# A change to a kernel

A Trainium2 kernel in raw Bass. Each change is traced through the code before it is run; then its result is given, and at the end why.

## The inputs

The reference program's inputs, by name, type and shape:

~~~text
L0_attn_hidden_states: float32 [8, 512, 256]
L0_attn_w_kv_d: float32 [256, 32]
L0_attn_w_q_d: float32 [256, 32]
L0_attn_w_k_u: float32 [32, 128]
L0_attn_w_q_u: float32 [32, 128]
L0_attn_w_v_u: float32 [32, 256]
L0_attn_w_rope_k: float32 [256, 128]
L0_attn_w_rope_q: float32 [32, 128]
L0_attn_w_o: float32 [256, 256]
L0_ffn_Wa: float32 [256, 768]
L0_ffn_Wp: float32 [256, 256]
L0_ffn_w_std: float32 [16]
L0_ffn_w_rec: float32 [16]
L1_attn_Wq: float32 [256, 2048]
L1_attn_Wk: float32 [256, 2048]
L1_attn_Wv: float32 [256, 2048]
L1_attn_Wo: float32 [2048, 256]
L1_attn_betas: float32 [1, 16, 1, 128]
L1_ffn_ln_gamma: float32 [256]
L1_ffn_ln_beta: float32 [256]
L1_ffn_spline_bases: float32 [64, 4, 16]
L1_ffn_spline_slopes: float32 [64, 4, 16]
L1_ffn_output_scale: float32 [64]
~~~

## The kernel

This version passes the check below. Parts that the changes do not touch are left out, as marked.

~~~python
import math
from contextlib import ExitStack
import numpy as np
import concourse.bass as bass
from concourse import mybir
F32 = mybir.dt.float32
BF16 = mybir.dt.bfloat16
ALU = mybir.AluOpType
ACT = mybir.ActivationFunctionType
AXX = mybir.AxisListType.X
P = 128
B, S, HID = 8, 512, 256
NBLK = S // P
KC = HID // P
H, HD = 16, 16
HH = HD // 2
# ... lines 17 to 19 left out
GH = 4
# ... lines 21 to 30 left out
DK = 128
SEG = 64
NSEG = S // SEG
NTILE, SLICE, GRID, PER_CLUSTER = 64, 4, 16, 8
NCLUSTER = NTILE // PER_CLUSTER
def shape_constants(phase):
# ... lines 37 to 54 left out
    half = HH // 2
# ... lines 56 to 73 left out
def wait_apart(eng, sem, value, seen):
    eng.wait_ge(sem, value)
    eng.sem_inc(seen, 1)
# ... lines 77 to 79 left out
    def sb(self, name, shape, dt=F32):
        return self.ctx.enter_context(self.nc.sbuf_tensor(name, shape, dt))
    def sem(self, name):
        return self.ctx.enter_context(self.nc.semaphore(name))
class Chain:
    def __init__(self, eng, sem):
        self.eng, self.sem, self.n = eng, sem, 0
    def __call__(self, ins):
        self.n += 1
        ins.then_inc(self.sem, 1)
        self.eng.wait_ge(self.sem, self.n)
PAR = 2
def upto(turn, p, per, c):
    return turn * (PAR * per) + (p * per + c)
def early(turn, p=0):
# ... lines 95 to 114 left out
def log_sigmoid(dve, nc, e, y, step, log_ready, turn, p):
    dve.wait_ge(step, upto(turn, p, N_SIG, 3))
    nc.vector.scalar_tensor_tensor(e, y, 0.0, e, ALU.min, ALU.subtract).then_inc(log_ready, 1)
# ... lines 118 to 120 left out
def load_layer0(nc, sc, w, cst, col, A):
    with ExitStack() as ctx:
# ... lines 123 to 162 left out
        def _(dve):
# ... lines 164 to 174 left out
            half = HH // 2
# ... lines 176 to 205 left out
def project_layer0(nc, ps, seen, w, cst, col, A, parts_dram, v_dram):
    with ExitStack() as ctx:
# ... lines 208 to 222 left out
        x_in = t.sem("x_in")
        stat_ready, var_ready, eps_added, rstd_ready = (t.sem(n) for n in ("stat_ready", "var_ready", "eps_added", "rstd_ready"))
        xn_ready, xt_psum, xt_ready = t.sem("xn_ready"), t.sem("xt_psum"), t.sem("xt_ready")
        d_psum, d_ready = t.sem("d_psum"), t.sem("d_ready")
        ffn_psum, ffn_full = t.sem("ffn_psum"), t.sem("ffn_full")
        rope_psum, rope_terms, rope_full = t.sem("rope_psum"), t.sem("rope_terms"), t.sem("rope_full")
        v_psum, v_ready = t.sem("v_psum"), t.sem("v_ready")
# ... lines 230 to 232 left out
        preset = t.sem("p_preset")
# ... lines 234 to 236 left out
        def _(sp):
            def load(turn, p):
                sp.dma_start(x[:, :, :], tokens(A["x"], turn * PAR + p)).then_inc(x_in, 16)
# ... lines 240 to 243 left out
            def batch(turn, p, last):
# ... lines 245 to 254 left out
                for kind in (ATTN, FFN):
                    sp.wait_ge(v_ready, upto(turn, p, 4, 2 * (kind + 1)))
# ... lines 257 to 259 left out
            for s in stored:
                sp.wait_ge(s, 16 * NPART * NHALF * B)
            for s in v_stored:
                sp.wait_ge(s, 16 * B)
        @block.gpsimd
        def _(pool):
            nc.gpsimd.memset(power[:, :], -0.5).then_inc(preset, 1)
            nc.gpsimd.memset(va[0][:], 1.0)
            nc.gpsimd.memset(va[1][:], 1.0).then_inc(preset, 1)
            pool.wait_ge(preset, 2)
# ... lines 270 to 274 left out
            def batch(turn, p, last):
                if not last:
                    inv_std(turn, p + 1)
                for n, tensor in enumerate(ORDER):
# ... lines 279 to 282 left out
                    nc.gpsimd.tensor_tensor(rest[tensor][:, :, :], full[tensor][:, :, :], part[tensor][:, 0, :, :], ALU.subtract).then_inc(rest_ready, 1)
                    wait_apart(pool, mid_ready, upto(turn, p, 4, n + 1), seen)
                    nc.gpsimd.tensor_tensor(part[tensor][:, 2, :, :], rest[tensor][:, :, :], part[tensor][:, 1, :, :], ALU.subtract).then_inc(lo_ready, 1)
            by_pairs(pool, inv_std, batch)
        @block.scalar
        def _(act):
            act.wait_ge(preset, 2)
            def take_x(turn, p):
                act.wait_ge(xt_psum, upto(turn, p, 1, 1))
                nc.scalar.activation(xT[p % PAR][:, :, :], ps[:, 4:6, :], ACT.Copy).then_inc(xt_ready, 1)
            def take_d(turn, p):
                act.wait_ge(d_psum, upto(turn, p, 1, 1))
                nc.scalar.activation(dT[p % PAR][:, :], ps[0:2 * LAT, 6, :], ACT.Copy).then_inc(d_ready, 1)
# ... lines 296 to 306 left out
            def take_v(turn, p, kind):
                if not (early(turn) and p == 0):
                    act.wait_ge(v_stored[kind], upto(turn, p, 16, 0))
                for j in range(2):
# ... lines 311 to 316 left out
                    done.then_inc(v_ready, 1)
# ... lines 318 to 335 left out
        def _(dve):
            def normalise(turn, p):
                dve.wait_ge(x_in, upto(turn, p, 16, 16))
# ... lines 339 to 350 left out
            def batch(turn, p, last):
                if not last:
                    dve.wait_ge(xt_psum, upto(turn, p, 1, 1))
# ... lines 354 to 365 left out
        def _(pe):
# ... lines 367 to 371 left out
            def turn_x(turn, p):
# ... lines 373 to 376 left out
                last.then_inc(xt_psum, 1)
# ... lines 378 to 393 left out
            def batch(turn, p, last):
                for n, name in enumerate(("q_f", "k_f")):
                    if n:
                        pe.wait_ge(d_ready, upto(turn, p, 1, 1))
# ... lines 398 to 401 left out
                if not (early(turn) and p == 0):
                    pe.wait_ge(v_ready, upto(turn, p, 4, 0))
# ... lines 404 to 424 left out
def attend_layer0(nc, ps, w, cst, col, parts_dram, v_dram, o_dram):
# ... lines 426 to 435 left out
    with ExitStack() as ctx:
# ... lines 437 to 452 left out
        m_step, preset = t.sem("max_step"), t.sem("a_preset")
        block = ctx.enter_context(nc.Block())
        def upto(turn, r, per, c):
            return turn * (NSLOT * per) + (r * per + c)
# ... lines 457 to 475 left out
        def _(sp):
            def load(turn, r):
# ... lines 478 to 481 left out
                for m in (NPART, NPART - 1, NPART - 2):
# ... lines 483 to 485 left out
                    sp.dma_start(ks[slot][row:row + m * HD, :, :].rearrange("p h n -> p (h n)"),
                                 k[one:one + 1, :, heads, :].rearrange("a d h n -> a d (h n)").broadcast_to([m, HD, GH * S])).then_inc(loaded[slot], 16)
# ... lines 488 to 490 left out
            def store(turn, r):
                sp.wait_ge(o_taken, upto(turn, r, 1, 1))
                for h in range(GH):
                    sp.dma_start(o_dram[r % 2][bass.ds(placed(turn, r) * GH + h, 1), :, :].rearrange("a c n -> (a c) n"),
                                 ot[r % 2][h * QUAD:h * QUAD + HD + 1, :]).then_inc(o_stored[r % 2], 16)
            def place_max(turn, r):
                sp.wait_ge(m_copied, upto(turn, r, 1, 1))
                rows = slice(STACK, STACK + MROWS)
                sp.dma_start(qs[r % NSLOT][rows, :, :],
                             turned[r % 2][rows, :].unsqueeze(1).broadcast_to([MROWS, GH, S])).then_inc(m_placed, 16)
# ... lines 501 to 516 left out
        def _(pe):
            pe.wait_ge(preset, 2)
# ... lines 519 to 611 left out
        def _(dve):
            nc.vector.memset(ps[:, 6, :], 0.0).then_inc(preset, 1)
            for n in range(NSLOT):
                last = nc.vector.tensor_copy(
                    ks[n][STACK:STACK + MROWS, :, :],
                    cst[STACK:STACK + MROWS, slice(*col["own_max"])].unsqueeze(2).broadcast_to([MROWS, GH, S]))
            last.then_inc(preset, 1)
            def maxima(turn, r, first=None):
# ... lines 620 to 626 left out
                nc.vector.tensor_tensor(mrest[:, :], negm[:, :], mp[:, :, 0], ALU.subtract).then_inc(m_step, 1)
# ... lines 628 to 630 left out
                nc.vector.tensor_tensor(mp[:, :, 2], mrest[:, :], mp[:, :, 1], ALU.subtract).then_inc(m_split, 1)
            units(dve, maxima)
def tokens(ap, b):
    return ap[bass.ds(b, 1), :, :].rearrange("a (k p) c -> p (a k) c", p=P)
def gate_layer0(nc, ps, seen, w, cst, col, A, o_dram, inv_dram, x1_dram):
    N_LOAD = 4 * KC
    with ExitStack() as ctx:
# ... lines 638 to 645 left out
        loaded, x_in, x1_out = ([t.sem(f"g_{n}{p}") for p in range(PAR)] for n in ("loaded", "x_in", "x1_out"))
        scaled, projected, gated, x1_ready = (t.sem("g_" + n) for n in ("scaled", "projected", "gated", "x1_ready"))
        sig_step, log_ready, by_gate, preset = (t.sem("g_" + n) for n in ("sig_step", "log_ready", "by_gate", "preset"))
        block = ctx.enter_context(nc.Block())
        @block.sync
        def _(sp):
            def load_x(turn, p):
                sp.dma_start(x[p % PAR][:, :, :], tokens(A["x"], turn * PAR + p)).then_inc(x_in[p % PAR], 16)
            def load(turn, p):
                b, q = turn * PAR + p, p % PAR
                for kind in (ATTN, FFN):
                    for c in range(KC):
                        heads = o_dram[kind][bass.ds(b * H + c * (P // HD), P // HD), :, :]
                        sp.dma_start(oT[q][kind][:, c, :], heads[:, 0:HD, :]).then_inc(loaded[q], 16)
                        sp.dma_start(sums[q][kind][:, c, :],
                                     inv_dram[kind][bass.ds(b * H + c * (P // HD), P // HD), :]
                                     .unsqueeze(1).broadcast_to([P // HD, HD, S])).then_inc(loaded[q], 16)
            def store(turn, p):
                sp.wait_ge(x1_ready, upto(turn, p, 1, 1))
                sp.dma_start(tokens(x1_dram, turn * PAR + p), x1[p][:, :, :]).then_inc(x1_out[p], 16)
# ... lines 666 to 674 left out
            with sp.Fori(0, B // PAR - 1) as turn:
                for p in range(PAR):
                    sp.wait_ge(projected, upto(turn, p, 2, 2))
                    load(turn, p + PAR)
                    store(turn, p)
                    load_x(turn, p + PAR)
            for p in range(PAR):
                store(B // PAR - 1, p)
                sp.wait_ge(x1_out[p], B // PAR * 16)
        @block.gpsimd
        def _(pool):
            def scale(turn, p):
                wait_apart(pool, loaded[p % PAR], (turn + p // PAR) * (16 * N_LOAD) + 16 * N_LOAD, seen)
                for kind in (ATTN, FFN):
                    nc.gpsimd.tensor_tensor(oT[p % PAR][kind][:, :, :], oT[p % PAR][kind][:, :, :],
                                            sums[p % PAR][kind][:, :, :], ALU.mult).then_inc(scaled, 1)
            def batch(turn, p, last):
# ... lines 692 to 695 left out
                wait_apart(pool, x_in[p], turn * 16 + 16, seen)
# ... lines 697 to 715 left out
        def _(act):
            act.wait_ge(preset, 1)
# ... lines 718 to 724 left out
        def _(dve):
            nc.vector.memset(one[:, :], 1.0).then_inc(preset, 1)
# ... lines 727 to 729 left out
            def batch(turn, p, last):
# ... lines 731 to 735 left out
                nc.vector.tensor_tensor(g[p][:, :], y_ps, e[p][:, :], ALU.mult).then_inc(by_gate, 1)
                dve.wait_ge(by_gate, upto(turn, p, 1, 1))
                nc.vector.tensor_tensor(g[p][:, :], s_ps, g[p][:, :], ALU.mult).then_inc(gated, 1)
            by_pairs(dve, None, batch)
def recur_layer1(nc, ps, seen, col, A, x1_dram, s1_dram):
    NGRP = 4
    NPAIR = NSEG // 2
    WB = DK + 1
    with ExitStack() as ctx:
        t = Scope(nc, ctx)
        cst = t.sb("cst1", [P, A["consts1"].shape[1]])
        wq, wk, wv = (t.sb("m_" + n, [P, KC, NGRP * GH * DK]) for n in ("wq", "wk", "wv"))
        NJ = NGRP * GH
        wo = t.sb("m_wo", [P, NJ, HID])
        share = t.sb("m_share", [P, 2, NGRP * GH])
        se = t.sb("m_se", [P, NGRP * GH])
        ident_b = t.sb("m_ident_b", [P, P], BF16)
        mask_b = t.sb("m_mask_b", [P, P], BF16)
        xs = t.sb("m_xs", [P, NBLK, HID])
# ... lines 755 to 763 left out
        sg = [[t.sb(f"m_sg{g}{h}", [P, NPAIR, 4, SEG]) for h in range(GH)] for g in range(2)]
        kn = [t.sb(f"m_kn{g}", [P, GH, NPAIR, DK]) for g in range(2)]
        v = [t.sb(f"m_v{g}", [P, NPAIR, GH, DK]) for g in range(2)]
        am = [t.sb(f"m_am{g}", [P, NPAIR, GH, DK]) for g in range(2)]
        at = [t.sb(f"m_at{g}", [P, GH, S]) for g in range(NGRP)]
        pr = t.sb("m_pr", [P, NPAIR, P])
        prT = t.sb("m_prT", [P, S])
# ... lines 771 to 778 stand in the diff
        stat_ready, power_set = t.sem("m_stat_ready"), t.sem("m_power_set")
        x_in, var_ready, eps_added, rstd_ready, xn_ready, xt_psum, xt_ready = (
            t.sem("m_" + n) for n in ("x_in", "var_ready", "eps_added", "rstd_ready", "xn_ready", "xt_psum", "xt_ready"))
        proj_ready, qk_ready, min_ready, exp_ready, sigq_ready, sigk_ready, sigk_placed = (
            t.sem(n) for n in ("proj_ready", "qk_ready", "min_ready", "exp_ready", "sigma_q_ready", "sigma_k_ready", "sigma_k_placed"))
        v_psum, v_ready, kn_psum, kn_ready = (t.sem(n) for n in ("v_psum1", "v_ready1", "kn_psum", "kn_ready"))
# ... lines 785 to 787 left out
        d_ready, rd_ready, tmp_ready, delta_ready, read_done, u_ready, mem_ready = (
            t.sem(n) for n in ("d_ready", "rd_ready", "tmp_ready", "delta_ready", "read_done", "u_ready", "mem_ready"))
        am_psum, at_ready, out_psum, acc_ready, stored = (
            t.sem(n) for n in ("am_psum", "at_ready", "out_psum1", "acc_ready", "s_stored"))
        def group_in(g):
            return 16 * (2 + 3 * (g + 1))
# ... lines 794 to 799 stand in the diff
                self.b, self.g = b + g // NGRP, g % NGRP
                self.par = g % 2
                self._b, self._g = b, g
            def upto(self, per, c):
                return self._b * (NGRP * per) + (self._g * per + c)
# ... lines 805 to 807 left out
            def first(self):
                return isinstance(self._b, int) and self._b == 0 and self._g == 0
        def khalf(s):
            return slice(SEG * (s % 2), SEG * (s % 2) + SEG)
        def qhalf(s):
            return khalf(s + 1)
        def region(lo, hi, part=slice(0, P)):
            return ps[part, 0:2, :].rearrange("p b (h c) -> p (b h) c", h=2)[:, :, lo:hi]
        def windows(turn, last):
            for g in range(NGRP):
                n = Group(turn, g)
                yield n, (None if last and g == NGRP - 1 else Group(turn, g + 1)), (None if n.first else Group(turn, g - 1))
# ... lines 820 to 832 stand in the diff
            sp.dma_start(cst[:, :], A["consts1"]).then_inc(w_in, 16)
            with nc.allow_non_contiguous_dma(reason="2048 words, once"):
                sp.dma_start(share[:, 0, :], A["betas"].rearrange("a h b p -> p (a h b)")).then_inc(w_in, 16)
            for g in range(NGRP):
                cols = slice(g * GH * DK, (g + 1) * GH * DK)
# ... lines 838 to 840 left out
            sp.dma_start(wo[:, :, :], A["Wo"].rearrange("(h p) n -> p h n", p=P)).then_inc(w_in, 16)
            sp.sem_inc(stored, 16)
            def store(b, g):
                sp.wait_ge(acc_ready, b * NGRP + (g + 1))
# ... lines 845 to 857 stand in the diff
            nc.gpsimd.memset(power[:, :], -0.5).then_inc(power_set, 1)
            pool.wait_ge(power_set, 1)
            def inv_std(b):
                wait_apart(pool, var_ready, b + 1, seen)
# ... lines 862 to 864 left out
            def place_keys(m, h):
                wait_apart(pool, sigk_ready, m.upto(GH, h + 1), seen)
                nc.gpsimd.tensor_copy(sg[m.par][h][:, :, 0:4:3, :], sk[:, :].rearrange("p (a b c) -> p a b c", a=NPAIR, b=2)).then_inc(sigk_placed, 1)
            def normalise(m, h):
                pool.wait_ge(rs_ready, m.upto(GH, h + 1))
                p = pr
                nc.gpsimd.tensor_tensor(p[:, :, :], p[:, :, :], prec[:, :].unsqueeze(2).broadcast_to([P, NPAIR, P]), ALU.mult).then_inc(pn_ready, 1)
            def window(n, m, o):
                if n is not None:
                    normalise(n, GH - 1)
                if m is not None:
                    for h in range(GH):
                        place_keys(m, h)
                        if h < GH - 1:
                            normalise(m, h)
                if n is not None and n.g == 1 and not (isinstance(n.b, int) and n.b == B - 1):
                    inv_std(n.b + 1)
            run(pool, lambda: inv_std(0), window)
        @block.tensor
        def _(pe):
# ... lines 885 to 889 left out
            def turn_x(b, first=False):
                pe.wait_ge(xn_ready, b + 1)
                if not first:
                    pe.wait_ge(qk_ready, (b * NGRP) * (2 * GH))
                for c in range(KC):
                    for k in range(NBLK):
                        last = nc.tensor.transpose(ps[:, 2 + c, k * P:(k + 1) * P], xs[:, k, c * P:(c + 1) * P], ident)
                last.then_inc(xt_psum, 1)
            def project(m, h, bank, c):
# ... lines 899 to 901 left out
                if c == 0 and not (m.first and h == 0):
                    pe.wait_ge(qk_ready, m.upto(2 * GH, 2 * h + bank - 3))
                weights = wq if bank == 2 else wk
                last = nc.tensor.matmul(ps[:, bank, :], weights[:, c, m.head(h) * DK:(m.head(h) + 1) * DK], xT[:, c, :],
# ... lines 906 to 908 left out
            def project_v(m, k, bank):
                product(ps[:, bank, :], [(xT[:, c, k * P:(k + 1) * P], wv[:, c, m.g * GH * DK:(m.g + 1) * GH * DK])
                                         for c in range(KC)]).then_inc(v_psum, 1)
            PROJECT_FIRST = ((2, 0), (2, 1), (3, 0))
            def turn_keys(m, h):
                pe.wait_ge(sigk_ready, m.upto(GH, h + 1))
                pe.wait_ge(v_ready, m.upto(NBLK, 2 if h == 0 else NBLK))
# ... lines 916 to 921 left out
            def score(m, h):
                pe.wait_ge(qk_ready, m.upto(2 * GH, 2 * h + 2))
                if not (m.first and h == 0):
                    pe.wait_ge(p_ready, m.upto(GH, h))
                nc.tensor.matmul(ps[:, 6, :].rearrange("p (a c) -> p a c", a=NPAIR), ident_b[:, :],
                                 mask_b[:, :].unsqueeze(1).broadcast_to([P, NPAIR, P]), start=True, stop=False, skip_group_check=True)
                for s in range(NSEG):
                    seg = slice(s * SEG, (s + 1) * SEG)
                    last = nc.tensor.matmul(ps[khalf(s), 6, seg], qT[:, seg], kT[:, seg],
                                            start=False, stop=(s >= NSEG - 2), skip_group_check=True)
                last.then_inc(sc_ready, 1)
            def turn_probs(m, h):
                pe.wait_ge(pn_ready, m.upto(GH, h + 1))
                if not (m.first and h == 0):
# ... lines 936 to 939 left out
            def local(m, h):
                pe.wait_ge(pt_ready, m.upto(GH, h + 1))
                pe.wait_ge(v_ready, m.upto(NBLK, NBLK))
                for p in range(NPAIR):
                    blk = slice(p * P, (p + 1) * P)
# ... lines 945 to 951 stand in the diff
                for h in range(GH):
                    last = nc.tensor.matmul(region(0, WB)[:, h, :], sg[n.par][h][:, s // 2, 2 * (s % 2):2 * (s % 2) + 2, :].rearrange("p a c -> p (a c)"),
                                            mem[:, h, :], start=True, stop=True)
                last.then_inc(d_ready, 1)
            def write_memory(n, s):
# ... lines 957 to 969 stand in the diff
            def emit(o, j):
                if j == 0:
                    pe.wait_ge(w_in, ALL_IN)
                    pe.wait_ge(at_ready, o.upto(GH, GH))
                heads = at[o.g][:, :, :].rearrange("p h (r j) -> p (h r) j", j=NJ)
                for i in range(j * NJ // 2, (j + 1) * NJ // 2):
                    last = nc.tensor.matmul(ps[:, 4, 0:HID], heads[:, :, i], wo[:, i, :], start=(i == 0), stop=(i == NJ - 1))
                if j:
# ... lines 978 to 984 stand in the diff
                            if n is not None:
                                pe.wait_ge(kn_ready, n.upto(GH, GH))
                            if not o.first:
                                pe.wait_ge(acc_ready, o.upto(1, 0))
                        else:
                            if m is not None:
                                pe.wait_ge(v_ready, m.upto(NBLK, 2))
# ... lines 992 to 996 left out
                    if m is not None:
# ... lines 998 to 1000 left out
                        elif s < 4:
                            if o is not None or (s == 1 and n is not None and not n.first):
                                if s == 1:
                                    if o is not None:
# ... lines 1005 to 1009 left out
                            if s == 3:
                                pe.wait_ge(kn_ready, m.upto(GH, 1))
                                pe.wait_ge(v_ready, m.upto(NBLK, 2))
                            project_v(m, s - 1, 4)
                            project_v(m, s, 5)
                    if o is not None and s in (5, 7):
                        if s == 5 and m is not None:
                            pe.wait_ge(v_ready, m.upto(NBLK, NBLK))
                        emit(o, (s - 5) // 2)
                    if n is not None and s < NUPD:
                        write_memory(n, s)
                    if m is not None and s % 2 == 0:
                        project(m, s // 2, 3, KC - 1)
                    if n is not None and s == 0:
                        turn_probs(n, GH - 1)
                    if n is not None and s == 1:
                        local(n, GH - 1)
                    if m is not None and s % 2 == 0 and s:
                        turn_probs(m, s // 2 - 1)
                    if m is not None and s % 2:
# ... lines 1030 to 1033 left out
                if n is not None and n.g == 2 and m is not None and not (isinstance(n.b, int) and n.b == B - 1):
                    turn_x(n.b + 1)
                if n is not None and m is None:
# ... lines 1037 to 1041 left out
            def prologue():
                pe.wait_ge(preset, 2)
                pe.wait_ge(w_in, group_in(0))
                turn_x(0, first=True)
            run(pe, prologue, window)
        @block.scalar
        def _(act):
            def take_x(b):
                act.wait_ge(xt_psum, b + 1)
# ... lines 1051 to 1058 left out
            def take_v(m, k, bank):
                act.wait_ge(v_psum, m.upto(NBLK, k + 1))
                nc.scalar.activation(v[m.par][:, k, :, :].rearrange("p h c -> p (h c)"), ps[:, bank, :], ACT.Copy).then_inc(v_ready, 1)
            def take_keys(m, h):
                act.wait_ge(kn_psum, m.upto(GH, h + 1))
                nc.scalar.activation(kn[m.par][:, h, :, :].rearrange("p a c -> p (a c)"), ps[:, 5, :], ACT.Copy).then_inc(kn_ready, 1)
            def probabilities(m, h):
                act.wait_ge(max_ready, m.upto(GH, h + 1))
                for p in range(NPAIR):
                    last = nc.scalar.activation(pr[:, p, :], ps[:, 6, p * P:(p + 1) * P], ACT.Exp,
                                                bias=negm[:, p:p + 1], scale=float(DK) ** -0.5, accum_out=psum_[:, p:p + 1])
                last.then_inc(p_ready, 1)
            def take_turned_probs(m, h):
                act.wait_ge(pt_psum, m.upto(GH, h + 1))
                nc.scalar.activation(prT[:, :], ps[:, 7, :], ACT.Copy).then_inc(pt_ready, 1)
            def take_local(m, h):
# ... lines 1075 to 1081 stand in the diff
                last.then_inc(read_done, 1)
            def take_out(o):
                act.wait_ge(out_psum, o.upto(1, 1))
                act.wait_ge(stored, o.upto(16 * GH, 16))
# ... lines 1086 to 1092 stand in the diff
                            take_qk(m, s // 2)
                        elif s < 4:
                            take_v(m, s - 1, 4)
                            take_v(m, s, 5)
                    if n is not None and s == 0:
                        take_turned_probs(n, GH - 1)
                    if n is not None and s == 1:
                        take_local(n, GH - 1)
                    if m is not None and s % 2 == 0 and s:
                        take_turned_probs(m, s // 2 - 1)
                    if o is not None and s == NSEG - 1:
                        take_out(o)
                    if m is not None and s % 2:
                        if s > 1:
                            take_local(m, s // 2 - 1)
                        take_keys(m, s // 2)
                        probabilities(m, s // 2)
                if n is not None and n.g == 2 and m is not None and not (isinstance(n.b, int) and n.b == B - 1):
                    take_x(n.b + 1)
                if n is not None and m is None:
                    take_out(n)
# ... lines 1114 to 1118 left out
            run(act, prologue, window)
        @block.vector
        def _(dve):
            def normalise_x(b):
                dve.wait_ge(rstd_ready, b + 1)
                for k in range(NBLK):
                    last = nc.vector.tensor_scalar(xs[:, k, :], xs[:, k, :], mv[:, k, 0:1], rstd[:, k:k + 1], ALU.subtract, ALU.mult)
                last.then_inc(xn_ready, 1)
            def stats_x(b):
                dve.wait_ge(x_in, b * 16 + 16)
                for k in range(NBLK):
                    last = nc.vector.bn_stats(stats[:, k, :], xs[:, k, :])
# ... lines 1131 to 1138 left out
            def sigma(m, h):
# ... lines 1140 to 1143 left out
                nc.vector.scalar_tensor_tensor(sg[m.par][h][:, :, 1:3, :].rearrange("p a b c -> p a (b c)"), pairs(qT), 1.0,
                                               pairs(eq), ALU.add, ALU.max).then_inc(sigq_ready, 1)
                dve.wait_ge(exp_ready, m.upto(2 * GH, 2 * h + 2))
                if not (m.first and h == 0):
                    dve.wait_ge(sigk_placed, m.upto(GH, h))
                nc.vector.scalar_tensor_tensor(sk[:, :], kT[:, :], 1.0, ek[:, :], ALU.add, ALU.max).then_inc(sigk_ready, 1)
            def maximum(m, h):
                dve.wait_ge(sc_ready, m.upto(GH, h + 1))
                nc.vector.tensor_reduce(negm[:, :], ps[:, 6, :].rearrange("p (a c) -> p a c", a=NPAIR), AXX, ALU.max, negate=True).then_inc(max_raw, 1)
                dve.wait_ge(max_raw, m.upto(GH, h + 1))
                nc.vector.tensor_scalar(negm[:, :], negm[:, :], float(DK) ** -0.5, None, ALU.mult).then_inc(max_ready, 1)
            def inv_sum(m, h):
                dve.wait_ge(p_ready, m.upto(GH, h + 1))
# ... lines 1157 to 1177 stand in the diff
                nc.vector.tensor_tensor(mem[:, :, :], region(0, WB), mem[:, :, :], ALU.add).then_inc(mem_ready, 1)
            def add_read(o, h, bank):
                dve.wait_ge(am_psum, o.upto(GH, h + 1))
                dve.wait_ge(bt_ready, o.upto(GH, h + 1))
                read = ps[:, bank, :].rearrange("p (a b c) -> p a b c", a=NPAIR, b=2)
                sum_ = at[o.g][:, h, :].rearrange("p (a b c) -> p a b c", a=NPAIR, b=2)
                for i in range(2):
                    last = nc.vector.scalar_tensor_tensor(sum_[:, :, i, :], read[:, :, 1 - i, :], share[:, 0, o.head(h):o.head(h) + 1],
                                                          sum_[:, :, i, :], ALU.mult, ALU.add)
                last.then_inc(at_ready, 1)
            def window(n, m, o):
                for s in range(NSEG):
                    if n is not None:
                        change(n, s)
                    if o is not None and s in (0, 2):
                        add_read(o, s, 5)
                        add_read(o, s + 1, 4)
                    if n is not None:
                        if s == 0:
                            inv_sum(n, GH - 1)
                    if m is not None and s % 2 == 0 and s:
                        inv_sum(m, s // 2 - 1)
                    if n is not None and s < NUPD:
                        update(n, s)
                    if m is not None:
                        if s % 2 == 0:
                            sigma(m, s // 2)
                        else:
                            maximum(m, s // 2)
                    if n is not None and n.g in (1, 2) and m is not None and s == 4 and not (isinstance(n.b, int) and n.b == B - 1):
                        if n.g == 1:
                            stats_x(n.b + 1)
                        else:
                            normalise_x(n.b + 1)
                if m is not None:
                    reset_memory(m)
                if n is not None and m is None:
                    for h, bank in enumerate(END_BANKS):
# ... lines 1216 to 1222 stand in the diff
                nc.vector.tensor_scalar(se[:, :], share[:, 0, :], -1.0, 80.0, ALU.mult, ALU.min).then_inc(share_clip, 1)
                dve.wait_ge(share_exp, 1)
                link(nc.vector.tensor_scalar(se[:, :], se[:, :], 1.0, None, ALU.add))
                link(nc.vector.reciprocal(share[:, 0, :], se[:, :]))
                nc.vector.tensor_scalar(share[:, 1, :], share[:, 0, :], -1.0, 1.0, ALU.mult, ALU.add).then_inc(share_ready, 1)
                stats_x(0)
                normalise_x(0)
            run(dve, prologue, window)
def mix_layer1(nc, ps, seen, col, A, x1_dram, s1_dram, out):
# ... lines 1232 to 1234 left out
    with ExitStack() as ctx:
# ... lines 1236 to 1238 left out
        xs, xf, s1 = ([t.sb(f"f_{n}{p}", [P, NBLK, HID]) for p in range(PAR)] for n in ("xs", "xf", "s1"))
        xn, sg = (t.sb("f_" + n, [P, NBLK, HID]) for n in ("xn", "sg"))
        xn_all = t.sb("f_xn_all", [P, B, NBLK * HID])
        hot_all = t.sb("f_hot_all", [P, B, NT])
        hotT_all = t.sb("f_hotT_all", [NTILE, B, S])
        sl_all = t.sb("f_sl_all", [P, B, NBLK * SLICE])
# ... lines 1245 to 1253 left out
        top = t.sb("f_top", [P, NBLK])
# ... lines 1255 to 1262 left out
        w_in, preset, want_step = t.sem("f_w_in"), t.sem("f_preset"), t.sem("f_want_step")
        x_in = [t.sem(f"f_x_in{p}") for p in range(PAR)]
# ... lines 1265 to 1271 left out
        first = ExitStack()
        block = first.enter_context(nc.Block())
# ... lines 1274 to 1279 left out
        def final(turn):
            return isinstance(turn, int) and turn == B // PAR - 1
# ... lines 1282 to 1291 left out
        def _(sp):
            def load(turn, p):
                sp.dma_start(xs[p % PAR][:, :, :], tokens(x1_dram, turn * PAR + p)).then_inc(x_in[p % PAR], 16)
            load(0, 0)
            for dst, src in ((gamma, A["gamma"]), (beta, A["beta"])):
                sp.dma_start(dst[:, :], src.unsqueeze(0).broadcast_to([P, HID])).then_inc(norm_in, 16)
            load(0, 1)
            for dst, src in (
                (cst[:, :], A["consts2"]),
                (slopes[:, :, :].rearrange("p a g -> p (a g)"), A["slopes"].rearrange("(o t) j g -> o (t j g)", o=1).broadcast_to([P, NTILE * SLICE * GRID])),
                (table[:, 0:SLICE * GRID], A["bases"].rearrange("t j g -> t (j g)")),
                (table[:, SLICE * GRID:2 * SLICE * GRID], A["slopes"].rearrange("t j g -> t (j g)")),
                (table[:, 2 * SLICE * GRID:2 * SLICE * GRID + 1], A["oscale"].unsqueeze(1)),
# ... lines 1305 to 1312 left out
        def _(pool):
            nc.gpsimd.memset(power[:, :], -0.5).then_inc(preset, 1)
            pool.wait_ge(preset, 1)
            pool.wait_ge(norm_in, 32)
            def inputs(turn, p):
# ... lines 1318 to 1324 left out
                nc.gpsimd.tensor_tensor(x[:, :, :], x[:, :, :], gamma[:, :].unsqueeze(1).broadcast_to([P, NBLK, HID]), ALU.mult).then_inc(pool_step, 1)
                wait_apart(pool, pool_step, upto(turn, p, 3, 3), seen)
                nc.gpsimd.tensor_tensor(x[:, :, :], x[:, :, :], beta[:, :].unsqueeze(1).broadcast_to([P, NBLK, HID]), ALU.add).then_inc(xf_ready, 1)
# ... lines 1328 to 1344 left out
        def _(act):
            def inputs(turn, p):
                act.wait_ge(xn_ready, upto(turn, p, 1, 1))
                nc.scalar.activation(xn_all[:, bass.ds(turn * PAR + p, 1), :], flat(xn).unsqueeze(1), ACT.Copy).then_inc(xn_copied, 1)
# ... lines 1349 to 1352 left out
            def batch(turn, p, last):
# ... lines 1354 to 1357 left out
                nc.scalar.activation(hot_all[:, b, :], hot[:, :].unsqueeze(1), ACT.Copy).then_inc(hot_copied, 1)
# ... lines 1359 to 1366 left out
        def _(dve):
# ... lines 1368 to 1378 left out
            def normalised(turn, p, dst, x, n, sem):
                dve.wait_ge(var_ready, upto(turn, p, 2, n + 1))
                dve.wait_ge(rstd_ready, upto(turn, p, 2, n + 1))
                for k in range(NBLK):
                    done = nc.vector.tensor_scalar(dst[:, k, :], x[:, k, :], mv[:, k, 0:1], rstd[:, k:k + 1], ALU.subtract, ALU.mult)
                done.then_inc(sem, 1)
            def inputs(turn, p, piece):
                q = p % PAR
                if piece == 0:
                    dve.wait_ge(x_in[q], (turn + p // PAR) * 16 + 16)
# ... lines 1389 to 1397 left out
            def batch(turn, p, last):
# ... lines 1399 to 1403 left out
                nc.vector.tensor_tensor(a[:, :, :], sg[:, :, :], want[:, :].unsqueeze(1).broadcast_to([P, NBLK, HID]), ALU.mult).then_inc(agreed, 1)
# ... lines 1405 to 1419 left out
                nc.vector.tensor_tensor(per_block(hot[:, :]), per_block(ts[:, :]), top[:, :].unsqueeze(2).broadcast_to([P, NBLK, NTILE]), ALU.is_equal).then_inc(hot_ready, 1)
# ... lines 1421 to 1454 left out
        def _(sp):
            def load(turn, p):
                b, q = turn * PAR + p, p % PAR
                sp.dma_start(s1[q][:, :, :], tokens(s1_dram, b)).then_inc(x_in[q], 16)
                sp.dma_start(xs[q][:, :, :], tokens(x1_dram, b)).then_inc(x_in[q], 16)
            def batch(turn, p, last):
                sp.wait_ge(mixed, upto(turn, p, 1, 1))
                sp.dma_start(tokens(out, turn * PAR + p), w1[p][:, :, :]).then_inc(stored[p], 16)
# ... lines 1463 to 1467 left out
            for p in range(PAR):
                sp.wait_ge(stored[p], 16 * (B // PAR))
# ... lines 1470 to 1487 left out
        def _(act):
            def place(turn, p):
                if not early(turn, p):
                    act.wait_ge(tab_psum, upto(turn, p, 1, 1 - PAR))
                nc.scalar.activation(hotT[p % PAR][:, :].unsqueeze(1), hotT_all[:, bass.ds(turn * PAR + p, 1), :], ACT.Copy).then_inc(hot_placed, 1)
# ... lines 1493 to 1503 left out
        def _(pool):
# ... lines 1505 to 1508 left out
            def batch(turn, p, last):
# ... lines 1510 to 1512 left out
                wait_apart(pool, x_in[p], turn * 32 + (FIRST_IN + 32), seen)
                wait_apart(pool, gated, upto(turn, p, 1, 1), seen)
                nc.gpsimd.tensor_tensor(x[:, :, :], x[:, :, :], s1[p][:, :, :], ALU.mult).then_inc(shared, 1)
                wait_apart(pool, shared, upto(turn, p, 1, 1), seen)
                nc.gpsimd.tensor_tensor(x[:, :, :], x[:, :, :], xs[p][:, :, :], ALU.add).then_inc(mixed, 1)
            by_pairs(pool, shift, batch)
        @block.vector
        def _(dve):
# ... lines 1521 to 1529 left out
            def spline(turn, p):
# ... lines 1531 to 1552 left out
                nc.vector.tensor_tensor(w2[q][:, :, :].rearrange("p k (t j) -> p k t j", j=SLICE),
                                        hot_all[:, b, :].rearrange("p a (k t) -> p (a k) t", k=NBLK).unsqueeze(3).broadcast_to([P, NBLK, NTILE, SLICE]),
                                        four(dl[:, :]).unsqueeze(2).broadcast_to([P, NBLK, NTILE, SLICE]), ALU.mult).then_inc(splined, 1)
                link.close()
            def batch(turn, p, last):
# ... lines 1558 to 1560 left out
                nc.vector.tensor_tensor(w1[p][:, :, :], w1[p][:, :, :], w2[p][:, :, :], ALU.mult).then_inc(gated, 1)
            by_pairs(dve, spline, batch)
def recurrent_d2_kernel(nc, A, cst_cols, cols1, cols2, out):
    with ExitStack() as ctx:
# ... lines 1565 to 1570 left out
        x1_dram = nc.dram_tensor("x1_dram", [B, S, HID], F32, kind="Internal").ap()
# ... lines 1572 to 1624 left out
~~~

## The check

Each version is built for the chip and then run in the instruction-level simulator with its race detector on. The run must end, and the outputs must be finite and agree with the reference within bounds. A version can fail by a data race, a semaphore race, a deadlock, NaN or inf, wrong values, a read of memory that it has not written, or a refusal by the build. The simulator fills memory that was never written with NaN and refuses most reads of bytes that still belong to an earlier tile.

## Change 1, to the kernel above

~~~diff
--- before.py
+++ after.py
@@ -771,8 +771,7 @@
         negm, psum_, prec = t.sb("m_negm", [P, NPAIR]), t.sb("m_psum", [P, NPAIR]), t.sb("m_prec", [P, NPAIR])
         mem = t.sb("m_mem", [P, GH, WB])
         rd = t.sb("m_rd", [P, GH])
-        tmp = t.sb("m_tmp", [P, GH, DK])
-        delta = t.sb("m_delta", [P, GH, WB])
+        delta = [t.sb(f"m_delta{n}", [P, GH, WB]) for n in range(2)]
         acc = t.sb("m_acc", [P, HID])
         w_in, preset, share_step = t.sem("w_in"), t.sem("m_preset"), t.sem("share_step")
         share_clip, share_exp, share_ready = t.sem("share_clip"), t.sem("share_exp"), t.sem("share_ready")
@@ -794,6 +793,7 @@
         ALL_IN = group_in(NGRP - 1) + 16
         END_BANKS = (5, 4, 0, 1)
         NUPD = NSEG - 1
+        NREAD = NSEG - 1
         block = ctx.enter_context(nc.Block())
         class Group:
             def __init__(self, b, g):
@@ -820,13 +820,9 @@
         def run(eng, prologue, window):
             prologue()
             window(None, Group(0, 0), None)
-            for n, m, o in windows(0, False):
-                window(n, m, o)
-            with eng.Fori(1, B - 1) as turn:
-                for n, m, o in windows(turn, False):
+            for turn in range(B):
+                for n, m, o in windows(turn, turn == B - 1):
                     window(n, m, o)
-            for n, m, o in windows(B - 1, True):
-                window(n, m, o)
         @block.sync
         def _(sp):
             sp.dma_start(xs[:, :, :], tokens(x1_dram, 0)).then_inc(x_in, 16)
@@ -845,13 +841,12 @@
                 rows = s1_dram[bass.ds(b, 1), :, :].rearrange("a (s g h r) c -> g h (a s) r c", s=NSEG, g=NGRP, h=GH)
                 for h in range(GH):
                     sp.dma_start(rows[g, h], acc[h * NSEG * 4:(h + 1) * NSEG * 4, :]).then_inc(stored, 16)
-            with sp.Fori(0, B - 1) as b:
-                sp.wait_ge(xt_psum, b + 1)
-                sp.dma_start(xs[:, :, :], tokens(x1_dram, b + 1)).then_inc(x_in, 16)
+            for b in range(B):
+                if b < B - 1:
+                    sp.wait_ge(xt_psum, b + 1)
+                    sp.dma_start(xs[:, :, :], tokens(x1_dram, b + 1)).then_inc(x_in, 16)
                 for g in range(NGRP):
                     store(b, g)
-            for g in range(NGRP):
-                store(B - 1, g)
             sp.wait_ge(stored, 16 * (1 + B * NGRP * GH))
         @block.gpsimd
         def _(pool):
@@ -945,7 +940,7 @@
                     last = nc.tensor.matmul(ps[:, 7, blk], v[m.par][:, p, h, :], prT[:, blk], start=True, stop=True)
                 last.then_inc(bt_psum, 1)
             def read_memory(n, s):
-                if s == 0:
+                if s == 1:
                     pe.wait_ge(sigq_ready, n.upto(GH, GH))
                     pe.wait_ge(sigk_placed, n.upto(GH, GH))
                 pe.wait_ge(mem_ready, n.upto(NSEG, s + 1))
@@ -957,13 +952,13 @@
                 if s == 0:
                     pe.wait_ge(kn_ready, n.upto(GH, GH))
                 pe.wait_ge(delta_ready, n.upto(NUPD, s + 1))
-                pe.wait_ge(read_done, n.upto(NSEG, s + 1))
-                half = khalf(s)
+                if s or not n.first:
+                    pe.wait_ge(read_done, n.upto(NREAD, s))
                 for h in range(GH):
-                    last = nc.tensor.matmul(region(0, WB)[:, h, :], kn[n.par][half, h, s // 2, :], delta[half, h, :], start=True, stop=True)
+                    last = nc.tensor.matmul(region(0, WB)[:, h, :], kn[n.par][:, h, s // 2, :], delta[s % 2][:, h, :], start=True, stop=True)
                 last.then_inc(u_ready, 1)
             def turn_read(o, h, bank):
-                pe.wait_ge(read_done, o.upto(NSEG, NSEG))
+                pe.wait_ge(read_done, o.upto(NREAD, NREAD))
                 for p in range(NPAIR):
                     last = nc.tensor.transpose(ps[:, bank, p * P:(p + 1) * P], am[o.par][:, p, h, :], ident)
                 last.then_inc(am_psum, 1)
@@ -978,7 +973,7 @@
                     last.then_inc(out_psum, 1)
             def window(n, m, o):
                 for s in range(NSEG):
-                    if n is not None:
+                    if n is not None and s:
                         read_memory(n, s)
                     if o is not None and s in (0, 2):
                         if s == 0:
@@ -1075,7 +1070,7 @@
                 act.wait_ge(bt_psum, m.upto(GH, h + 1))
                 nc.scalar.activation(at[m.g][:, h, :], ps[:, 7, :], ACT.Copy, scale=share[:, 1, m.head(h):m.head(h) + 1]).then_inc(bt_ready, 1)
             def take_read(n, s):
-                act.wait_ge(rd_ready, n.upto(NSEG, s + 1))
+                act.wait_ge(rd_ready, n.upto(NREAD, s))
                 half = qhalf(s)
                 for h in range(GH):
                     last = nc.scalar.activation(am[n.par][half, s // 2, h, :], region(0, DK, half)[:, h, :], ACT.Copy, scale=rd[half, h:h + 1])
@@ -1086,7 +1081,7 @@
                 nc.scalar.activation(acc[:, :], ps[:, 4, 0:HID], ACT.Copy).then_inc(acc_ready, 1)
             def window(n, m, o):
                 for s in range(NSEG):
-                    if n is not None:
+                    if n is not None and s:
                         take_read(n, s)
                     if m is not None:
                         if s % 2 == 0:
@@ -1157,21 +1152,23 @@
                 nc.vector.reciprocal(prec[:, :], psum_[:, :]).then_inc(rs_ready, 1)
             def reset_memory(n):
                 if not n.first:
-                    dve.wait_ge(read_done, n.upto(NSEG, 0))
+                    dve.wait_ge(read_done, n.upto(NREAD, 0))
                 nc.vector.memset(mem[:, :, 0:DK], 0.0)
                 nc.vector.memset(mem[:, :, DK:WB], 1.0 / DK).then_inc(mem_ready, 1)
             def change(n, s):
-                dve.wait_ge(d_ready, n.upto(NSEG, s + 1))
+                half = khalf(s)
+                if s == 0:
+                    dve.wait_ge(v_ready, n.upto(NBLK, NBLK))
+                    nc.vector.tensor_copy(delta[0][half, :, 0:DK], v[n.par][half, 0, :, :]).then_inc(delta_ready, 1)
+                    return
+                dve.wait_ge(d_ready, n.upto(NREAD, s))
                 nc.vector.reciprocal(rd[:, :], region(DK, WB)[:, :, 0]).then_inc(rd_ready, 1)
                 if s == NUPD:
                     return
-                half = khalf(s)
-                dve.wait_ge(rd_ready, n.upto(NSEG, s + 1))
-                nc.vector.tensor_tensor(tmp[half, :, :], region(0, DK, half), rd[half, :].unsqueeze(2).broadcast_to([SEG, GH, DK]), ALU.mult).then_inc(tmp_ready, 1)
-                if s == 0:
-                    dve.wait_ge(v_ready, n.upto(NBLK, NBLK))
-                dve.wait_ge(tmp_ready, n.upto(NUPD, s + 1))
-                nc.vector.tensor_tensor(delta[half, :, 0:DK], v[n.par][half, s // 2, :, :], tmp[half, :, :], ALU.subtract).then_inc(delta_ready, 1)
+                dve.wait_ge(rd_ready, n.upto(NREAD, s))
+                nc.vector.tensor_tensor(delta[s % 2][half, :, 0:DK], region(0, DK, half), rd[half, :].unsqueeze(2).broadcast_to([SEG, GH, DK]), ALU.mult).then_inc(tmp_ready, 1)
+                dve.wait_ge(tmp_ready, n.upto(NUPD - 1, s))
+                nc.vector.tensor_tensor(delta[s % 2][half, :, 0:DK], v[n.par][half, s // 2, :, :], delta[s % 2][half, :, 0:DK], ALU.subtract).then_inc(delta_ready, 1)
             def update(n, s):
                 dve.wait_ge(u_ready, n.upto(NUPD, s + 1))
                 dve.wait_ge(mem_ready, n.upto(NSEG, s + 1))
@@ -1216,7 +1213,12 @@
                         add_read(n, h, bank)
             def prologue():
                 link = Chain(dve, share_step)
-                nc.vector.memset(delta[:, :, DK:WB], 1.0).then_inc(preset, 1)
+                for n in range(2):
+                    nc.vector.memset(delta[n][qhalf(n), :, :], 0.0)
+                    nc.vector.memset(delta[n][khalf(n), :, DK:WB], 1.0)
+                for n in range(2):
+                    last = nc.vector.memset(am[n][qhalf(0), 0, :, :], 0.0)
+                last.then_inc(preset, 1)
                 dve.wait_ge(w_in, group_in(0))
                 nc.vector.tensor_copy(ident_b[:, :], cst[:, slice(*col["ident"])])
                 nc.vector.tensor_copy(mask_b[:, :], cst[:, slice(*col["mask_seg"])]).then_inc(preset, 1)
~~~

### Trace

1. The hunks in order.
   - Tiles: `tmp` (4*128*4 = 2048 B per partition) goes, and `delta` becomes two tiles of 4*129*4 = 2064 B. Net growth is 16 B.
   - `NREAD = NSEG - 1` = 7.
   - `run`: the `Fori` over turns becomes a Python loop over 8 turns.
   - SP: the `Fori` over batches becomes a Python loop, with the load guarded by `b < B - 1`.
   - PE `read_memory`: the `sigq_ready` and `sigk_placed` waits move to s == 1.
   - PE `write_memory`: all 128 partitions of `kn` and `delta[s % 2]`; the `read_done` count changes.
   - `turn_read`: `read_done` counted by NREAD. PE window: no read at s = 0.
   - ACT: `take_read` counts by NREAD and is skipped at s = 0.
   - DVE: `reset_memory` and `change` are recounted; s = 0 copies `v` into `delta[0]`; the product goes into `delta` in place.
   - DVE prologue: memsets of `delta` halves and of `am[n][qhalf(0), 0]`, with one `preset` increment.

2. Unrolled groups. Turn 0, g = 0: n = Group(0,0), m = Group(0,1), o = None through `n.first`. Turn 1, g = 0: n = Group(1,0), o = Group(1,-1), with b = 0, g = 3, par = 1, and `upto(per, c)` = 4*per - per + c = 3*per + c, the right base. Turn 0, g = 3: m = Group(0,4), base 4*per. Turn 7, g = 3: `last` is true and m is None. The guards on `n.b == B - 1` now see integers throughout; at b = 6 they give `inv_std(7)`, and at b = 7 nothing. Trip counts equal the old 1 + 6 + 1.

3. SP. For b = 0..6 it waits `xt_psum >= b + 1`, loads batch b + 1, then makes four stores; for b = 7 it only stores. That is the old sequence, and the final 16*(1 + 8*4*4) = 2064 still matches 128 stores plus the initial `sem_inc`.

4. Is skipping segment 0's read correct in value? `reset_memory` sets columns 0:DK of `mem` to 0 and column DK to 1/DK. The retrieved rows are therefore 0 times a reciprocal, so delta is `v` and the read is 0. The query rows of s = 0 are `qhalf(0)` = 64:128, block 0, which is what the prologue zeroes in both `am` tiles. Later `take_read` writes: s = 1 is rows 0:64 block 0; s = 2 is rows 64:128 block 1; s = 7 is rows 0:64 block 3. None touches rows 64:128 of block 0, so the zero lasts for all 32 groups. With s = 1..7 every byte of `am` has a writer before `turn_read`.

5. Is the full-height contraction the same sum? For s = 0, `delta[0]` holds v in 0:64 and zeros in `qhalf(0)` = 64:128, all 129 columns. For s = 1, `delta[1]` holds data in 64:128 and zeros in `qhalf(1)` = 0:64. Column DK is 1.0 only in `khalf(n)`. `change` writes only `delta[s % 2][half, :, 0:DK]` with half = `khalf(s)`, so the zeros and ones survive. The other half of `kn` comes from `take_keys`, which copies all partitions of `ps[:, 5, :]`, and `kn_ready` at `n.upto(GH, GH)` covers it at s = 0. Zero times finite adds nothing. Both operands start at partition 0.

6. Who orders the prologue memsets before PE? Six memsets run on DVE and only the last increments `preset`; the later `mask_b` copy brings it to 2, and PE waits `preset, 2`. The Trainium skill's VectorE page says the queue is strict FIFO, and that the next op does not start until the pipe empties unless the engine's hold rules let it start earlier. Does a trailing increment then suffice? PE's first read of `delta` also waits for `delta_ready`, incremented by the DVE after `dve.wait_ge(w_in, ...)`, a `Chain` of two waited instructions and the whole first window. Its first `am` read is later still. Closed, and the increment count stays 2.

7. Counts per group.
   - `d_ready`: s = 1..7, 7. DVE waits `n.upto(NREAD, s)`: 1 at s = 1, 7 at s = 7.
   - `rd_ready`: 7, used by `take_read` and `change` at s.
   - `read_done`: 7.
   - `tmp_ready`: s = 1..6, 6 = NUPD - 1, waited at s.
   - `delta_ready`: s = 0 once and s = 1..6 once each, 7 = NUPD; PE waits s + 1.
   - `mem_ready`: 1 reset + 7 updates = 8 = NSEG; unchanged.
   Group 1 at s = 1 waits `d_ready` 8, the eighth increment. All agree on the printed lines.

8. Banks 0 and 1 at s = 0. `write_memory(n, 0)` is now the first write of a group. Could the previous group still be reading? It waits `read_done >= n.upto(7, 0)`, the previous s = 7 read. That ACT read follows `rd_ready`, so DVE's reciprocal is done; and PE's own read at s = 7 had waited `mem_ready` 8, so `update(6)` is done. Group (0,0) skips the wait and has no earlier region access in the printed lines. At s = 3, PE waits `read_done` 3 (ACT done) and `delta_ready` 4 (DVE done). Then `read_memory(n, s + 1)` waits for the update's `mem_ready`. ACT and DVE reading together touch opposite 64-partition halves, hence different quadrants.

9. Reuse of `delta[0]` by `change(n, 0)`, which no longer waits on `d_ready`. The last reader is `write_memory(prev, 6)`; DVE's `update(prev, 6)` waited `u_ready` 7 before. Within a group, `change(n, 2)` follows `update(n, 1)`, past the read at s = 0. `v` is covered by `v_ready` at `n.upto(NBLK, NBLK)`. The copy is [64, 4, 128] on both sides. In `change(n, s >= 1)` the product is waited through `tmp_ready` before the subtract, whose output equals its second input exactly. `v` and `delta` both start at the same half, so the two SBUF inputs share a start quadrant.

10. `rd` and `mem`. `rd` at s is overwritten after `update(s - 1)`, whose `u_ready` follows `read_done` s - 1; at s = 1, `reset_memory` had already waited the previous group's 7. The reset of `mem` has the same wait, so PE's s = 7 read is done. The first consumer of a reset is now `update(n, 0)`, with its wait on `mem_ready` 1.

11. Did the removed waits at s = 0 guard something else? DVE `sigma(m, 0)` overwrites `sg[m.par]`, last read by o's s = 7. Formerly `d_ready` of n intervened; now `reset_memory(n)` at the end of the previous window waited all 7 of o's `read_done`. Pool's `place_keys` follows through `sigk_ready`. `sk` and its PE readers: `update(n, 0)` still precedes `sigma(m, 0)` and needs `u_ready`, which PE issues after the former window, and matmuls complete in order. ACT loses its `rd_ready` wait, so `take_qk(m, 0)` may start earlier over `qT` and `kT`; but `probabilities(n, 3)` had waited `max_ready`, which follows `sigma(n, 3)` and `score(n, 3)`. `read_memory(n, 1)` is the first `sg` reader and carries both moved waits.

12. Deadlock at s = 0. DVE `change(n, 0)` needs `v_ready`, met by ACT in the preceding window; PE then needs `delta_ready` and `kn_ready`, both made before or independently of this write; `update(n, 0)` needs `u_ready`. No edge turns back, and the old cross-engine edges at s = 0 were removed, not reversed.

13. Weighing. No certain or possible fault was found. The riskiest new access is PE's write of banks 0 and 1 at s = 0 without a preceding read; `pe.wait_ge(read_done, n.upto(NREAD, s))` closes it. What remains open is only a use of the recounted semaphores in lines left out. The forecast is a pass.

Verdict before the run: it passes the check (chance of passing: 88 in 100).

### Result

The version passed the check. It also gave the right result on a Trainium2 chip.

## Why change 1 passed

A near version was refused by the build:

~~~text
AssertionError: ran out of SBUF while allocating tensor m_delta1 (dt.float32[128, 4, 129]); need 2064B, have 1840B (base=227504, top=229344)
  line 1625, in kernel: recurrent_d2_kernel(nc, A, cols0, cols1, cols2, out)
  line 1599, in recurrent_d2_kernel: recur_layer1(nc, ps, seen, cols1, A, x1_dram, s1_dram)
  line 775, in recur_layer1: delta = [t.sb(f"m_delta{n}", [P, GH, WB]) for n in range(2)]
  line 81, in sb: return self.ctx.enter_context(self.nc.sbuf_tensor(name, shape, dt))
~~~

From that version to this one:

~~~diff
--- before.py
+++ after.py
@@ -772,5 +772,4 @@
         mem = t.sb("m_mem", [P, GH, WB])
         rd = t.sb("m_rd", [P, GH])
-        tmp = t.sb("m_tmp", [P, GH, DK])
         delta = [t.sb(f"m_delta{n}", [P, GH, WB]) for n in range(2)]
         acc = t.sb("m_acc", [P, HID])
@@ -1168,7 +1167,7 @@
                     return
                 dve.wait_ge(rd_ready, n.upto(NREAD, s))
-                nc.vector.tensor_tensor(tmp[half, :, :], region(0, DK, half), rd[half, :].unsqueeze(2).broadcast_to([SEG, GH, DK]), ALU.mult).then_inc(tmp_ready, 1)
+                nc.vector.tensor_tensor(delta[s % 2][half, :, 0:DK], region(0, DK, half), rd[half, :].unsqueeze(2).broadcast_to([SEG, GH, DK]), ALU.mult).then_inc(tmp_ready, 1)
                 dve.wait_ge(tmp_ready, n.upto(NUPD - 1, s))
-                nc.vector.tensor_tensor(delta[s % 2][half, :, 0:DK], v[n.par][half, s // 2, :, :], tmp[half, :, :], ALU.subtract).then_inc(delta_ready, 1)
+                nc.vector.tensor_tensor(delta[s % 2][half, :, 0:DK], v[n.par][half, s // 2, :, :], delta[s % 2][half, :, 0:DK], ALU.subtract).then_inc(delta_ready, 1)
             def update(n, s):
                 dve.wait_ge(u_ready, n.upto(NUPD, s + 1))
~~~

The change could most easily have broken on SBUF space. Two `delta` tiles take 4*129*4 = 2064 B each per partition, where one tile and `tmp` (4*128*4 = 2048 B) stood, so the change adds 16 B only because `tmp` is gone.

The near version kept `tmp`. Its build stopped at `m_delta1`: "need 2064B, have 1840B", short by 224 B (229344 - 227504 = 1840). Without `tmp` the base is 2048 B lower, so 3888 B are free there. `m_delta1` leaves about 1,800 B, and `acc` (256*4 = 1024 B) leaves under 800 B. The deciding rule is the limit in the message; the sizes come from the code.

Dropping `tmp` is sound because the product goes into `delta[s % 2][half, :, 0:DK]` and the subtract rewrites exactly those bytes. `dve.wait_ge(tmp_ready, n.upto(NUPD - 1, s))` orders the two DVE instructions. The VectorE page says a same-engine read-after-write needs this, since the drain is no visibility fence. The tensor engine reads only after `delta_ready`, which the subtract raises, so it never sees the bare product.

The tile's earlier reader is `write_memory` at least two segments back (at s = 1 it is the previous group's s = 5), and `update` has waited for its `u_ready`. Removing the `tmp_ready` wait was not run.

The trace in hindsight. Step 9 decided the in-place product: `tmp_ready` orders it before the subtract, whose output and second input are the same bytes. Recounted: `tmp_ready` rises 6 times a group and `delta_ready` 7, as step 7 has it.

Step 6 misplaces a source: the strict FIFO of the VectorE queue is stated on the PSUM and TensorE pages, not on the VectorE page; its conclusion stands. 

Step 1's "Net growth is 16 B" is right, but no later step weighs it, and step 13 names the PSUM write at s = 0 as the riskiest place. The near version shows that space was closer, with under 800 B left after `acc` in the passing one. Other tiles are in left-out lines, so the total could not be formed beforehand.

The pass settles step 13's open doubt about recounted semaphores in left-out lines, and step 8's about region accesses before the first group.

To carry over. When one SBUF tile becomes two in a nearly full kernel, add up the bytes gained and freed. Where a scratch tile is folded into its destination, check that a wait orders the two writes and that readers wait on the second.
